# A change to a kernel

A Trainium2 kernel in raw Bass for eight cores. Each change is traced through the code before it is run; then its result is given, and at the end why.

## The inputs

From the reference program:

~~~python
kernel_name = 'mk_adj_resnorm_d2_adj_256_ad6de9'
~~~

The reference program's inputs, by name, type and shape, before any split over the cores:

~~~text
x: float32 [16, 1024, 256]
adj: float32 [16, 1024, 1024]
L0_gnn_W1: float32 [5, 256, 512]
L0_gnn_b1: float32 [5, 512]
L0_gnn_W2: float32 [5, 512, 256]
L0_gnn_b2: float32 [5, 256]
L0_gnn_fusion_w: float32 [5]
L1_gnn_w_se: float32 [3, 256]
L1_gnn_b_se: float32 [3]
L1_gnn_conv1_w: float32 [256, 256, 1]
L1_gnn_bn1_g: float32 [256]
L1_gnn_bn1_b: float32 [256]
L1_gnn_bn1_m: float32 [256]
L1_gnn_bn1_v: float32 [256]
L1_gnn_conv2_w: float32 [256, 256, 17]
L1_gnn_bn2_g: float32 [256]
L1_gnn_bn2_b: float32 [256]
L1_gnn_bn2_m: float32 [256]
L1_gnn_bn2_v: float32 [256]
L1_gnn_w_msg: float32 [256, 256]
L1_gnn_b_msg: float32 [256]
L1_gnn_w_ih: float32 [768, 512]
L1_gnn_b_ih: float32 [768]
L1_gnn_w_hh: float32 [768, 256]
L1_gnn_b_hh: float32 [768]
~~~

## The kernel

This version passes the check below. Parts that the changes do not touch are left out, as marked.

~~~python
from contextlib import ExitStack
import numpy as np
import concourse.bass as bass
from concourse import mybir
P = 128
NCORES = 8
NB, N, D = 16, 1024, 256
B = NB // NCORES
DC = D // P
NT = N // P
H2 = N // 2
DH = 512
# ... lines 13 to 17 left out
GP = 32
GR = B * GP
TAPS, PAD = 17, 8
NPAIR = (TAPS + 1) // 2
PQ = (N + 2 * PAD) // 4
HQ = PQ + 2
# ... lines 24 to 37 left out
    def sem(self, name):
        return self.ctx.enter_context(self.nc.semaphore(f"{self.tag}_{name}"))
class Region:
    def __init__(self, nc, start, size):
        self.nc, self.end, self.limit = nc, start, start + size
    def sb(self, name, shape, dt=F32):
        at = self.end
        self.end += -(-4 * int(np.prod(shape[1:])) // 32) * 32
        assert self.end <= self.limit, (name, self.end - self.limit)
        return self.nc.alloc_sbuf_tensor_at(name, shape, dt, offset=at)
# ... lines 48 to 55 left out
def whole_program(nc, t):
    with ExitStack() as ctx:
        m = Space(nc, ctx, "f")
        TAP_BYTES = 4 * DC * NPAIR * D
        STREAM_BYTES = 4 * 2 * DC * 2 * PQ
        SLOTS = 3
        at = [-(-nc.sbuf_base // 32) * 32]
        def region(size):
            at[0] += size
            return Region(nc, at[0] - size, size)
        f = Shared()
        x_place = region(2 * 4 * B * DC * N)
        xhi = f.xhi = x_place.sb("xhi", [P, B, DC, N], F32R)
        xlo = f.xlo = x_place.sb("xlo", [P, B, DC, N], F32R)
        pair_place = region(TAP_BYTES)
        pairs = Region(nc, pair_place.end, TAP_BYTES).sb("pairs", [P, DC, NPAIR, D])
        y = f.y = Region(nc, pair_place.end, TAP_BYTES).sb("y", [P, DC, B, N])
        f.ylo = pair_place.sb("ylo", [P, DC, B, N], F32R)
        w2_place = Region(nc, pair_place.end - 4 * DC * B * N, TAP_BYTES)
        f.even, f.odd = region(TAP_BYTES), region(TAP_BYTES)
        even = Region(nc, f.even.end, TAP_BYTES).sb("even", [P, DC, NPAIR, D])
        odd = Region(nc, f.odd.end, TAP_BYTES).sb("odd", [P, DC, NPAIR, D])
        f.taps = region(4 * 4 * DC * 3 * D)
        taps_place = Region(nc, f.taps.end, 4 * 4 * DC * 3 * D)
        whi = taps_place.sb("whi", [P, 2, DC * 3, D], F32R)
        wlo = taps_place.sb("wlo", [P, 2, DC * 3, D], F32R)
        f.h = region(4 * 2 * DC * 4 * HQ)
        h4 = Region(nc, f.h.end, 4 * 2 * DC * 4 * HQ).sb("h4", [P, 2 * DC, 4, HQ])
        early_at = at[0]
        f.p = region(STREAM_BYTES)
        Pt = Region(nc, f.p.end, STREAM_BYTES).sb("Pt", [P, 2 * DC, 2, PQ])
        f.stream_hi = [region(STREAM_BYTES) for _k in range(SLOTS)]
        f.stream_lo = [region(STREAM_BYTES) for _k in range(SLOTS)]
# ... lines 89 to 96 stand in the diff
        x1 = Region(nc, f.sums.end, 4 * B * NT * D).sb("x1", [P, B, NT, D])
        w1 = g.sb("w1", [P, NG, DC, DH])
        w2 = [(g if k == 0 else w2_place).sb(f"w2_{k}", [P, HC, D])[:, :, :] for k in range(NG)]
        x0T = g.sb("x0T", [P, DC, GR])
        small = g.sb("small", [GR, 2 * NG * GR + GR + 2 * NG])
        gmask, geye = [small[:, k * NG * GR:(k + 1) * NG * GR].rearrange("p (g n) -> p g n", g=NG) for k in range(2)]
        adj0, member, fw = [small[:, 2 * NG * GR + a:2 * NG * GR + b] for a, b in (
            (0, GR), (GR, GR + NG), (GR + NG, GR + 2 * NG))]
        b1 = g.sb("b1", [P, NG, HC])
        b2 = g.sb("b2", [GP, NG, D])
        A = g.sb("A", [GR, NG, GR])
        nadjT = g.sb("nadjT", [GR, NG, GR])
        deg, deg0, dsafe, dpow, dhave, dinv, ghalf = [g.sb(n, [GR, NG]) for n in (
            "deg", "deg0", "dsafe", "dpow", "dhave", "dinv", "ghalf")]
# ... lines 111 to 113 left out
        hT = Region(nc, f.taps.end + 3 * 4 * DC * 3 * D, 4 * DC * 3 * D).sb("hT", [P, NG, HC, GR])
        sup2 = Region(nc, f.taps.end + 2 * 4 * DC * 3 * D, 4 * DC * 3 * D).sb("sup2", [GR, NG, D])
# ... lines 116 to 118 left out
        w1_place = Region(nc, f.taps.end + 4 * DC * 3 * D, 4 * DC * 3 * D)
# ... lines 120 to 126 left out
        f.spare = region(nc.sbuf_usable_end // 32 * 32 - at[0])
# ... lines 128 to 130 left out
        scale = f.spare.sb("scale", [P, 2, DC])
# ... lines 132 to 147 left out
        x_st = m.sem("x1_stored")
# ... lines 149 to 173 left out
        c1 = m.sem("conv1_multiplied")
        hr = m.sem("h_ready")
        chain = m.sem("bn_chain")
        pows = m.sem("bn_powered")
        gs0 = m.sem("first_pairs_summed")
        gs = m.sem("pairs_summed")
        outer_r = m.sem("outer_taps_summed")
        mid_r = m.sem("inner_taps_ready")
        ts = m.sem("taps_summed_by_dma")
        yb = m.sem("y_begun")
        wh = m.sem("tap_hi_ready")
        wo = m.sem("tap_lo_ready")
        pr = m.sem("P_ready")
        dr0 = m.sem("D_first_half_ready")
# ... lines 188 to 193 stand in the diff
        yi = m.sem("y_set")
        ya = m.sem("y_added")
        yr = m.sem("y_ready")
        PS = (1, 0, 2)
        SUMS = [(c, j, 3 * a + max(0, k - 1)) for a, c in enumerate(PS) for k, j in enumerate((0, 3, 1, 2))]
        NS, ND = len(SUMS), 9
        ADDS = {0: (0,), 3: (1,), 1: (0, 1), 2: (0, 1)}
        START = {j: [(0, 0), (1, 1), (0, 3)] for j in (0, 1, 2)} | {3: [(1, 0), (0, 2), (1, 3)]}
        LAST_USE = [max(n for n, sm in enumerate(SUMS) if sm[2] == k) for k in range(ND)]
        OPS = [(n, odd, co) for n, sm in enumerate(SUMS) if n > 1 for odd in ADDS[sm[1]] for co in range(DC)]
# ... lines 204 to 209 stand in the diff
        UNITS = [((0,), range(4, 8), 4), ((1,), range(4, 8), 8), ((0,), range(1, 4), 11), ((1,), range(1, 4), 14),
                 ((0, 1), range(0, 1), 16)]
        NU = len(UNITS)
        X1_STORES = 16 * sum(len(u[0]) for u in UNITS)
        def span(e):
            bs, ks, _n = UNITS[e]
            return slice(bs[0], bs[-1] + 1), slice(ks[0] * P, (ks[-1] + 1) * P)
        def part_of(bank, e):
            bs, ks, _n = UNITS[e]
            return bank[:, 0:len(bs) * len(ks) * P].rearrange("p (b w) -> p b w", b=len(bs))
        def taps(c, i):
            if c == 1:
                return pairs[:].rearrange("p c k n -> p (c k) n")[:, i::3, :]
            return (even, odd)[c // 2][:].rearrange("p c k n -> p (c k) n")[:, i::3, :]
        def tap_source(n):
            c, j, _k = SUMS[n]
            return taps(c, {0: 0, 3: 2, 1: 2 if n < 4 else 0, 2: 1}[j]), j in (1, 2)
        FILLS = [(w[0], int(w[1])) for w in "U0 U1 T0 U2 U3 U4 H0 H1 S0 H2 S1 O0 H3 S2 O1 H4 S3 O2 S4 O3 O4".split()]
        ACT_FILLS = [w for w in FILLS if w[0] in "UHS"]
        def bank_of(step, k):
            return pY[FILLS.index((step, k)) % 4]
        def x_bank(e, ci):
            return pY[ci] if e in (2, 4) else pT[ci]
        def h_bank(e, c):
            return pY[2 + c] if e % 2 else pH[c]
# ... lines 235 to 240 stand in the diff
            @block.sync
            def _(sp):
                def load_x(e):
                    q, nh = e % 2, 1 - e // 2
                    sp.dma_start(x1[:, q, 4 * nh:4 * nh + 4, :], t["x"][q][:, 4 * nh:4 * nh + 4, :]).then_inc(x_ld[e], 16)
                sp.dma_start(x0T[:], t["l0_xT"]).then_inc(ld, 16)
                for k in range(NG):
                    sp.dma_start(w1[:, k], t["l0_w1"][:, k]).then_inc(w1l[k], 16)
                    if k == 0:
                        sp.dma_start(small[:], t["l0_small"]).then_inc(gl, 16)
                load_x(0)
                sp.dma_start(w1stage[:], t["conv1_w"]).then_inc(cl, 16)
                sp.dma_start(bn[:], t["bn"]).then_inc(cl, 16)
                for k in range(NG):
# ... lines 255 to 259 left out
                for i in range(DC):
                    sp.dma_start(even[:, i, :, :], t["conv2_w"][:, i, 0::2, :]).then_inc(wl, 16)
# ... lines 262 to 264 left out
                for bs, ks, ready in UNITS:
                    sp.wait_ge(x1r, ready)
                    for b in bs:
                        at = slice(ks[0], ks[-1] + 1)
                        sp.dma_start(t["x1"][b][:, at, :], x1[:, b, at, :]).then_inc(x_st, 16)
                sp.wait_ge(x_st, X1_STORES)
                nodes_late()
            @block.gpsimd
            def _(pool):
                nc.gpsimd.memset(ghalf[:, :], -0.5).then_inc(hset, 1)
                nc.gpsimd.memset(half[:, :], -0.5).then_inc(hset, 1)
                nc.gpsimd.memset(odd[:, :, NPAIR - 1, :], 0.0).then_inc(pads, 1)
                nc.gpsimd.memset(h4[:, :, :, 0:PAD // 4], 0.0).then_inc(pads, 1)
                nc.gpsimd.memset(h4[:, :, :, (PAD + N) // 4:HQ], 0.0).then_inc(pads, 1)
                pool.wait_ge(hset, 2)
                def rstd_of(ph):
                    bs, ks = PHASES[ph]
                    at = (slice(None), slice(bs[0], bs[-1] + 1), slice(ks[0], ks[-1] + 1))
                    pool.wait_ge(vep, 2 * ph + 2)
                    h = half[:, 0:len(bs) * len(ks)].rearrange("p (b k) -> p b k", b=len(bs))
# ... lines 285 to 296 stand in the diff
                rstd_of(0)
                pool.wait_ge(chain, 1)
                nc.gpsimd.tensor_tensor(bnp[:].rearrange("p a c -> p (a c)"), scale[:].rearrange("p a c -> p (a c)"),
# ... lines 300 to 311 stand in the diff
            def _(act):
                def taps_high(n):
                    src, inner = tap_source(n)
                    if n == 1:
                        act.wait_ge(gs, 1)
                        act.wait_ge(wh, 1)
                    if n >= 2:
                        act.wait_ge(c2, DC * (n - 1))
                    if inner and n < 4:
                        act.wait_ge(mid_r, n - 1)
                    elif inner and n % 4 == 2:
                        act.wait_ge(ts, 32 * (n // 4))
                    elif inner:
                        act.wait_ge(mid_r, 2 + n // 4)
                    nc.scalar.activation(whi[:, n % 2], src, ACT.Copy, scale=0.5 if inner else 1.0).then_inc(wh, 1)
                def scale_x(ph):
                    act.wait_ge(rst, 2 * ph + 2)
                    for b, k in PHASE_TILES[ph]:
                        nc.scalar.activation(x1[:, b, k, :], x1[:, b, k, :], ACT.Identity, scale=rstd[:, b, k:k + 1],
                                             bias=offset[:, b, k:k + 1]).then_inc(x1r, 1)
                def high_x(e):
                    bs, cols = span(e)
                    for ci in range(DC):
                        act.wait_ge(xt, DC * e + ci + 1)
                        nc.scalar.copy(xhi[:, bs, ci, cols], part_of(x_bank(e, ci), e)).then_inc(xhr, 1)
                def relu_h(e):
                    bs, cols = span(e)
                    at = slice((PAD + cols.start) // 4, (PAD + cols.stop) // 4)
                    for c in range(DC):
# ... lines 341 to 343 left out
                        nc.scalar.activation(h4[:, 2 * c + bs.start:2 * c + bs.stop, :, at],
                                             part_of(h_bank(e, c), e).rearrange("p b (w r) -> p b r w", r=4), ACT.Relu,
                                             scale=scale[:, 0, c:c + 1], bias=shift[:, 0, c:c + 1]).then_inc(hr, 1)
                def await_fill(step, k):
                    act.wait_ge(gm, ACT_FILLS.index((step, k)) + 1)
                    return bank_of(step, k)
                def read_sup1(k):
                    nc.scalar.copy(sup1[:, k, :], await_fill("U", k)[0:GR, :]).then_inc(gr, 1)
                def relu_group(k):
                    bank = await_fill("H", k)
                    for e in range(HC):
                        ins = nc.scalar.activation(hT[:, k, e, :], bank[:, e * GR:(e + 1) * GR], ACT.Relu,
                                                   bias=b1[:, k, e:e + 1])
                    ins.then_inc(gr, 1)
                def read_sup2(k):
                    nc.scalar.copy(sup2[:, k, :], await_fill("S", k)[0:GR, 0:D]).then_inc(gr, 1)
                read_group = {"U": read_sup1, "H": relu_group, "S": read_sup2}
                def weight_out(k):
                    act.wait_ge(orr, k + 1)
                    if k >= 3:
                        act.wait_ge(fr_g, k - 1)
                    out = fused if k == 0 else act2[:, k % 2]
                    nc.scalar.activation(out[:, :, :], pre[:, k % 2], ACT.Relu, scale=wmem[0:GP, k:k + 1]).then_inc(ar, 1)
                def high_d(k):
                    a = k % SLOTS
                    for i in range(DC):
                        if k == 0 and i == 0:
                            act.wait_ge(dr0, 1)
                        else:
# ... lines 373 to 378 stand in the diff
                    for co in range(DC):
                        act.wait_ge(c2, DC * n + co + 1)
                        nc.scalar.activation(M0[:, co, n, :], pY[2 * (n % 2) + co][:, :], ACT.Copy,
                                             scale=1.0 - 2 * n).then_inc(mr0, 1)
                def begin_y(co, b):
                    if co == b == 0:
                        act.wait_ge(wo, 4)
                    nc.scalar.activation(y[:, co, b, :], xhi[:, b, co, :].bitcast(F32), ACT.Identity,
                                         bias=shift[:, 1, co:co + 1]).then_inc(yb, 1)
                (nodes_early, bias_s, hi_rows, exps, hi_msg, hi_A, weights_high, first_gate_weights,
                 nodes_late) = nodes_scalar(act)
                act.dma_start(ident[:], t["ident"]).then_inc(il, 16)
                act.dma_start(b1[:], t["l0_b1"]).then_inc(b1l, 16)
                act.wait_ge(wm, 1)
                nc.scalar.activation(wexp[:, :], fw, ACT.Exp, bias=wmax[:, :], accum_out=wsum[:, :]).then_inc(we, 1)
                act.wait_ge(b1l, 16)
                for step, k in ACT_FILLS:
# ... lines 396 to 398 left out
                    if (step, k) == ("U", 4):
                        act.wait_ge(cl, 32)
                        nc.scalar.copy(w1hi[:], w1stage[:]).then_inc(cw, 1)
# ... lines 402 to 422 left out
                for k in range(1, SLOTS):
                    high_d(k)
                for n in range(NS):
# ... lines 426 to 431 left out
                    if n in STREAM_AT:
                        high_d(STREAM_AT[n])
# ... lines 434 to 454 left out
            def _(v):
# ... lines 456 to 458 left out
                def link(ins):
                    links[0] += 1
                    ins.then_inc(dve, 1)
                    v.wait_ge(dve, links[0])
                def norm(ph):
                    bs, ks = PHASES[ph]
                    at = (slice(None), slice(bs[0], bs[-1] + 1), slice(ks[0], ks[-1] + 1))
# ... lines 466 to 472 left out
                    nc.vector.tensor_scalar(veps[at], mv[at + (1,)], EPS, None, ALU.add).then_inc(vep, 1)
                    nc.vector.tensor_scalar(negmean[at], mv[at + (0,)], -1.0, None, ALU.mult).then_inc(vep, 1)
                def bn_coefficients():
                    v.wait_ge(cl, 32)
                    nc.vector.tensor_scalar(scale[:, :, :], bn[:, :, 3, :], EPS, None, ALU.add).then_inc(chain, 1)
                    v.wait_ge(pows, 1)
                    nc.vector.tensor_tensor(scale[:, :, :], bn[:, :, 0, :], bnp[:, :, :], ALU.mult).then_inc(chain, 1)
                    v.wait_ge(chain, 2)
                    nc.vector.tensor_tensor(shift[:, :, :], bn[:, :, 2, :], scale[:, :, :], ALU.mult).then_inc(chain, 1)
                    v.wait_ge(chain, 3)
                    nc.vector.tensor_tensor(shift[:, :, :], bn[:, :, 1, :], shift[:, :, :], ALU.subtract).then_inc(chain, 1)
                    nc.vector.tensor_scalar(minus_scale[:, :], scale[:, 1, :], -1.0, None, ALU.mult).then_inc(chain, 1)
                def low_x(e):
                    bs, cols = span(e)
                    for ci in range(DC):
                        v.wait_ge(xhr, DC * e + ci + 1)
                        nc.vector.tensor_tensor(xlo[:, bs, ci, cols], part_of(x_bank(e, ci), e), xhi[:, bs, ci, cols].bitcast(F32),
                                                ALU.subtract).then_inc(xlr, 1)
                def bias_out(k):
# ... lines 492 to 494 left out
                    nc.vector.tensor_tensor(pre[:, k % 2], bank_of("O", k)[0:GP, :].rearrange("p (b d) -> p b d", b=B),
                                            b2[:, k, :].unsqueeze(1).to_broadcast([GP, B, D]), ALU.add).then_inc(orr, 1)
                def add_out(k):
# ... lines 498 to 502 left out
                    nc.vector.tensor_tensor(fused[:, :, :], fused[:, :, :], act2[:, k % 2], ALU.add).then_inc(fr_g, 1)
                def sum_pairs(i):
                    nc.vector.tensor_tensor(taps(1, i), taps(0, i), taps(2, i), ALU.add).then_inc(gs, 1)
                def outer_taps(a):
# ... lines 507 to 509 left out
                    v.wait_ge(wo, 4 * a + 1)
                    nc.vector.tensor_tensor(taps(c, 0), taps(c, 0), taps(c, 2), ALU.add).then_inc(outer_r, 1)
                def low_d(k):
                    a = k % SLOTS
                    for i in range(DC):
                        v.wait_ge(dh, DC * k + i + 1)
                        ch = slice(2 * i, 2 * i + 2)
                        nc.vector.tensor_tensor(Dlo[:, a, ch, :, 0:DW], Dt[:, a, ch, :, 0:DW],
                                                Dhi[:, a, ch, :, 0:DW].bitcast(F32), ALU.subtract).then_inc(dl, 1)
                def inner_difference(a):
                    c = PS[a]
                    v.wait_ge(ts, 32 * a)
                    nc.vector.scalar_tensor_tensor(taps(c, 1), taps(c, 1), -2.0, taps(c, 0), ALU.mult, ALU.add).then_inc(mid_r, 1)
                def inner_taps(a, minus):
                    c = PS[a]
                    if minus:
                        v.wait_ge(mid_r, 2 * a + 1)
                    else:
                        v.wait_ge(outer_r, a + 1)
                        v.wait_ge(wo, 4 * a + 2)
                    nc.vector.tensor_tensor(taps(c, 1 if minus else 2), taps(c, 0), taps(c, 1),
                                            ALU.subtract if minus else ALU.add).then_inc(mid_r, 1)
                def taps_low(n):
                    src, inner = tap_source(n)
                    v.wait_ge(wh, n + 1)
                    if inner:
                        nc.vector.scalar_tensor_tensor(wlo[:, n % 2], src, 0.5, whi[:, n % 2].bitcast(F32),
                                                       ALU.mult, ALU.subtract).then_inc(wo, 1)
                    else:
                        nc.vector.tensor_tensor(wlo[:, n % 2], src, whi[:, n % 2].bitcast(F32), ALU.subtract).then_inc(wo, 1)
                def stream(k):
                    c, j, a = PS[k // 3], k % 3, k % SLOTS
                    to = Dt[:, a]
                    if j == 0 and c == 0:
                        nc.vector.tensor_tensor(Pt[:, :, :, :], h4[:, :, 0::2, 0:PQ], h4[:, :, 1::2, 0:PQ], ALU.subtract).then_inc(pr, 1)
                        v.wait_ge(pr, 1)
                    if j == 0 and c == 2:
                        v.wait_ge(dr, 6)
                        nc.vector.tensor_tensor(Pt[:, :, 0, :], h4[:, :, 2, 0:PQ], h4[:, :, 1, 0:PQ], ALU.subtract).then_inc(pr, 1)
                        nc.vector.tensor_tensor(Pt[:, :, 1, :], h4[:, :, 0, 1:PQ + 1], h4[:, :, 3, 0:PQ], ALU.subtract).then_inc(pr, 1)
                        v.wait_ge(pr, 3)
                    S = h4[:, :, 1::2, :] if c == 1 else Pt[:, :, :, :]
                    lo, hi = slice(0, DW), slice(1, DW + 1)
                    if k >= SLOTS:
                        v.wait_ge(c2, DC * (LAST_USE[k - SLOTS] + 1))
                    if k == 0:
                        for i in range(DC):
                            v.wait_ge(hr, DC * (NU - 1) + i + 1)
                            ch = slice(2 * i, 2 * i + 2)
                            nc.vector.tensor_tensor(to[:, ch, :, lo], S[:, ch, :, lo], S[:, ch, :, hi],
                                                    ALU.subtract).then_inc((dr0, dr)[i], 1)
                        low_d(0)
                    elif j == 0:
                        nc.vector.tensor_tensor(to[:, :, :, lo], S[:, :, :, lo], S[:, :, :, hi], ALU.subtract).then_inc(dr, 1)
                    elif j == 1:
                        nc.vector.tensor_tensor(to[:, :, 0, lo], S[:, :, 1, lo], S[:, :, 0, hi], ALU.add)
                        nc.vector.tensor_tensor(to[:, :, 1, lo], S[:, :, 0, hi], S[:, :, 1, hi], ALU.add).then_inc(dr, 1)
                    else:
                        nc.vector.tensor_tensor(to[:, :, 0, lo], S[:, :, 0, hi], S[:, :, 1, lo], ALU.subtract)
                        nc.vector.tensor_tensor(to[:, :, 1, lo], S[:, :, 1, hi], S[:, :, 0, hi], ALU.subtract).then_inc(dr, 1)
                def y_part(co, p, odd):
                    return y[:, co, :, :].rearrange("p b (w r) -> p b w r", r=4)[:, :, :, 2 * odd + p]
                def sums(n, ops=slice(None)):
# ... lines 573 to 578 stand in the diff
                    for odd, co in [(odd, co) for odd in ADDS[j] for co in range(DC)][ops]:
                        at = OPS.index((n, odd, co))
                        v.wait_ge(c2, DC * n + co + 1)
                        if at > 1:
                            v.wait_ge(sr, at - 1)
                        minus = j == 3 or (j == 2 and odd)
                        bank = pY[2 * (n % 2) + co][:, :]
                        if c == 2:
                            view = y_part(co, 1, odd)
                            nc.vector.scalar_tensor_tensor(
                                view, bank.rearrange("p (b w) -> p b w", b=B),
                                minus_scale[:, co:co + 1] if minus else scale[:, 1, co:co + 1], view,
                                ALU.mult, ALU.add).then_inc(sr, 1)
                            continue
                        so_far = M0 if c == 0 and j in (0, 3) else to
                        nc.vector.tensor_tensor(to[:, co, odd, :], so_far[:, co, odd, :], bank,
                                                ALU.subtract if minus else ALU.add).then_inc(sr, 1)
                def add_up(p, co):
                    v.wait_ge(yi, 16 * B * DC)
                    v.wait_ge(sr, OPS_TO[7 if p == 0 else 3])
                    for odd in range(2):
                        view = y_part(co, p, odd)
                        ins = nc.vector.scalar_tensor_tensor(
                            view, (Y0, M0)[p][:, co, odd, :].rearrange("p (b w) -> p b w", b=B), scale[:, 1, co:co + 1], view,
                            ALU.mult, ALU.add)
                    ins.then_inc(ya, 1)
# ... lines 605 to 608 left out
                def last_sums(n):
                    if n < 4:
                        sums(NS - 1, slice(n, n + 1))
# ... lines 612 to 618 left out
                link(nc.vector.tensor_tensor(A[:], A[:], geye, ALU.add))
                link(nc.vector.tensor_reduce(deg[:, :], A[:], axis=AX, op=ALU.add))
                link(nc.vector.tensor_scalar(deg0[:, :], deg[:, :], 0.0, None, ALU.is_equal))
                link(nc.vector.tensor_tensor(dsafe[:, :], deg[:, :], deg0[:, :], ALU.add))
                link(nc.vector.tensor_scalar(dhave[:, :], deg0[:, :], -1.0, 1.0, ALU.mult, ALU.add))
# ... lines 624 to 657 left out
                nc.vector.tensor_tensor(x1[0:GN, :, 0, :], x1[0:GN, :, 0, :], fused[0:GN], ALU.add).then_inc(fadd, 1)
# ... lines 659 to 662 left out
                nc.vector.tensor_tensor(taps(1, 0), taps(0, 0), taps(2, 0), ALU.add).then_inc(gs0, 1)
                low_x(2)
                low_x(3)
                v.wait_ge(gs0, 1)
                nc.vector.tensor_copy(whi[:, 0], tap_source(0)[0]).then_inc(wh, 1)
                low_x(4)
                taps_low(0)
                v.wait_ge(pads, 3)
                stream(0)
                sum_pairs(2)
                v.wait_ge(gs, 1)
                taps_low(1)
                sum_pairs(1)
                outer_taps(0)
# ... lines 677 to 684 stand in the diff
                    if n > 2:
                        sums(n - 1)
                    if n in (7, 8):
                        add_up(1, n - 7)
                    if n == NS - 2:
                        operands(0, 0)
                    if 1 <= n < NS - 1:
                        taps_low(n + 1)
                    if n == NS - 3:
# ... lines 694 to 700 stand in the diff
                    if n == 2:
                        nodes_early()
                    if n == NS - 2:
                        operands(0, 1)
                    if n >= NS - 2:
                        add_up(0, n - NS + 2)
                low_msg(0, 0)
                mask(0, 0)
                low_msg(0, 1)
                mask(0, 1)
                low_msg(0, 2)
                mask(0, 2)
                for k in range(3, NT // 2 + 1):
                    low_msg(0, k)
# ... lines 715 to 718 left out
            def _(pe):
                def transposes(e):
                    bs, ks, ready = UNITS[e]
                    pe.wait_ge(x1r, ready)
                    for ci in range(DC):
                        if e == 2:
                            pe.wait_ge(orr, NG)
                        elif e:
                            pe.wait_ge(xlr, DC * max(0, e - 2) + ci + 1)
                        for at, (b, k) in enumerate((b, k) for b in bs for k in ks):
                            ins = nc.tensor.transpose(x_bank(e, ci)[:, at * P:(at + 1) * P],
                                                      x1[:, b, k, ci * P:(ci + 1) * P], ident[:, :])
                        ins.then_inc(xt, 1)
                def conv1(e):
# ... lines 733 to 735 left out
                    for c in range(DC):
# ... lines 737 to 740 left out
                        cs = slice(c * P, (c + 1) * P)
# ... lines 742 to 744 left out
                def await_read(step, k):
                    if step == "T":
                        pe.wait_ge(nt, 1)
                    elif step == "O":
                        pe.wait_ge(orr, k + 1)
                    else:
                        pe.wait_ge(gr, ACT_FILLS.index((step, k)) + 1)
                def bank_free(step, k):
                    fill = FILLS.index((step, k))
                    if fill >= 4:
                        await_read(*FILLS[fill - 4])
                def transpose_adj(k):
                    pe.wait_ge(il, 16)
                    pe.wait_ge(an, 1)
                    for k in range(NG):
                        ins = nc.tensor.transpose(bank_of("T", 0)[0:GR, k * GR:(k + 1) * GR], A[:, k, :], ident[0:GR, 0:GR])
                    ins.then_inc(tr, 1)
                def project(k):
                    pe.wait_ge(w1l[k], 16)
                    bank_free("U", k)
                    for c in range(DC):
                        ins = nc.tensor.matmul(bank_of("U", k)[0:GR, :], x0T[:, c, :], w1[:, k, c, :],
                                               start=c == 0, stop=c == DC - 1)
                    ins.then_inc(gm, 1)
                def hidden(k):
# ... lines 770 to 772 left out
                    for e in range(HC):
                        ins = nc.tensor.matmul(bank_of("H", k)[:, e * GR:(e + 1) * GR], sup1[:, k, e * P:(e + 1) * P],
                                               nadjT[:, k, :], start=True, stop=True)
                    ins.then_inc(gm, 1)
                def support(k):
# ... lines 778 to 780 left out
                    for e in range(HC):
                        ins = nc.tensor.matmul(bank_of("S", k)[0:GR, 0:D], hT[:, k, e, :], w2[k][:, e, :],
                                               start=e == 0, stop=e == HC - 1)
                    ins.then_inc(gm, 1)
                def group_out(k):
                    await_read("S", k)
                    bank_free("O", k)
                    for b in range(B):
                        ins = nc.tensor.matmul(bank_of("O", k)[0:GP, b * D:(b + 1) * D], nadjT[:, k, b * GP:(b + 1) * GP],
                                               sup2[:, k, :], start=True, stop=True)
                    ins.then_inc(om, 1)
                def conv2(n):
                    c, j, k = SUMS[n]
                    a = k % SLOTS
                    pe.wait_ge(wo, n + 1)
                    if n in (2, 3):
                        pe.wait_ge(mr0, DC * (n - 1))
                    elif n >= 4:
                        pe.wait_ge(sr, OPS_TO[n - 2])
                    for ci in range(DC):
                        if n == NS - 1 and ci == 1:
# ... lines 802 to 808 stand in the diff
                                if (c, j, L) == (2, 3, 2):
                                    continue
                                par, at = START[j][L]
                                cols = [d[:, a, 2 * ci:2 * ci + 2, par, at:at + H2 // 2] for d in (Dhi, Dlo)]
                                cs = slice(co * P, (co + 1) * P)
                                steps.append((whi[:, n % 2, 3 * ci + L, cs], wlo[:, n % 2, 3 * ci + L, cs], cols[0], cols[1]))
                            ins = products(nc, pY[2 * (n % 2) + co][:, :].rearrange("p (b w) -> p b w", b=B), steps,
                                           start=ci == 0, stop=ci == DC - 1)
                            if ci == DC - 1:
                                ins.then_inc(c2, 1)
                pe.wait_ge(ld, 16)
                fill = {"U": project, "T": transpose_adj, "H": hidden, "S": support, "O": group_out}
                for step, k in FILLS:
                    fill[step](k)
# ... lines 823 to 847 left out
def nodes_stage(nc, t, m, f):
# ... lines 849 to 865 left out
    wmstg = Region(nc, f.spare.end, 2048).sb("wmstg", [P, DC, D])
    bmsg = f.spare.sb("bmsg", [P, 2 * D])
    msgh = f.even.sb("msgh", [P, NT, D], F32R)
    msgl = f.even.sb("msgl", [P, NT, D], F32R)
    outt = f.even.sb("outt", [P, 2, D])
    mt_ = f.h.sb("mt", [P, 2, 2 * D])
    ss = f.h.sb("ss", [SK, 2, H2])
    vhi = f.h.sb("vhi", [LR, H2])
    vlo = f.h.sb("vlo", [LR, H2])
    vt = f.h.sb("vt", [LR, 2, H2])
    Lr = f.p.sb("Lr", [LR, N], F32R)
    Rr = f.p.sb("Rr", [LR, N], F32R)
    adj = f.odd.sb("adj", [P, 4, H2])
    E = f.odd.sb("E", [P, 4, H2])
    x1 = f.odd.sb("n_x1", [P, 2, D])
    Ahi = f.stream_lo[0].sb("Ahi", [P, 3, H2], F32R)
    gn = f.stream_lo[0].sb("gn", [P, 2 * D])
    Alo = f.stream_hi[0].sb("Alo", [P, 3, H2], F32R)
    rz = f.stream_hi[0].sb("rz", [P, 2 * D])
    stage_c = Region(nc, f.stream_lo[1].end, 2 * 4 * W3)
    mhi = f.stream_lo[1].sb("mhi", [P, 2, DC, H2], F32R)
    stage_a = Region(nc, f.stream_hi[1].end, 2 * 4 * W3)
    chi = f.stream_hi[1].sb("chi", [P, 2, DC, H2], F32R)
    stage_b = Region(nc, f.stream_hi[2].end, 2 * 4 * W3)
    th = f.stream_hi[2].sb("th", [P, 2 * D])
    n_arg, nn, old, new, res, upd = [f.stream_hi[2].sb(n, [P, D]) for n in ("n_arg", "nn", "old", "new", "res", "upd")]
    mlo = f.stream_lo[2].sb("mlo", [P, 2, DC, H2], F32R)
    places = [r.sb(f"wstg{k}", [P, W3])[:, :] for k, r in enumerate((stage_a, stage_a, stage_c, stage_c, stage_b, stage_b))]
    wihh = f.taps.sb("wihh", [P, XK, 3 * D], F32R)
    wihl = f.taps.sb("wihl", [P, XK, 3 * D], F32R)
    whhh = f.sums.sb("whhh", [P, DC, 3 * D], F32R)
    whhl = f.sums.sb("whhl", [P, DC, 3 * D], F32R)
    gate_b = f.sums.sb("gate_b", [P, 4 * D])
# ... lines 899 to 903 left out
    wo = m.sem("n_weights_lo")
# ... lines 905 to 970 left out
    def shares(eng, ops, b, k):
# ... lines 972 to 975 left out
        ops.tensor_scalar(old[:, :], th[:, D:2 * D], 0.5, 1.5, ALU.mult, ALU.add).then_inc(old_s, 1)
        ops.tensor_scalar(new[:, :], th[:, D:2 * D], -0.5, 0.5, ALU.mult, ALU.add).then_inc(new_r, 1)
# ... lines 978 to 985 left out
    def sync(sp):
# ... lines 987 to 989 left out
        def load_adj(b, n):
# ... lines 991 to 993 left out
            sp.dma_start(adj[:, n % 4, :], t["adjT"][b][:, k, h * H2:(h + 1) * H2]).then_inc(al[n % 4], 16)
# ... lines 995 to 1001 left out
        def body(b):
            gates, nxt = b > 0, b + 1 < B
            for n in range(STEPS):
# ... lines 1005 to 1007 left out
                elif n + 4 < STEPS:
                    load_adj(b, n + 4)
                elif nxt:
# ... lines 1011 to 1025 left out
        def late():
            sp.wait_ge(wo, NM)
# ... lines 1028 to 1050 left out
    def gpsimd(pool):
# ... lines 1052 to 1054 left out
        def split_c(b, h):
            pool.wait_ge(ch_r, 2 * b + h + 1)
            at = slice(h * H2, (h + 1) * H2)
            nc.gpsimd.tensor_tensor(f.ylo[:, :, b, at], y[:, :, b, at], chi[:, h].bitcast(F32), ALU.subtract).then_inc(cl_r, 1)
# ... lines 1059 to 1083 left out
    def scalar(act):
        def weights_high(n):
            _s, place, hi, _l = WTS[n]
            act.wait_ge(wl[n], 16)
            nc.scalar.copy(hi, place).then_inc(wh, 1)
        def bias_s(b):
            if first(b):
                act.wait_ge(ld, 48)
                act.wait_ge(hs, 1)
            for h in range(2):
                act.wait_ge(s_m, 2 * b + h + 1)
                if not first(b):
                    act.wait_ge(v_m, 2 * b - 1 + h)
                nc.scalar.activation(ss[0:SR, h, :], pP[h][0:SR, :], ACT.Identity, bias=bse[:, :]).then_inc(s_r, 1)
        def hi_rows(b, h):
            act.wait_ge(v_m, 2 * b + h + 1)
            if not (first(b) and h == 0):
                act.wait_ge(lr_r, 4 * b + 2 * h)
            nc.scalar.copy(vhi[:, :].bitcast(F32R), pP[h][0:LR, :]).then_inc(vh_r, 1)
# ... lines 1103 to 1108 stand in the diff
        def exps(b, n):
            act.wait_ge(d_m, STEPS * b + n + 1)
            if first(b) and n == 0:
                act.wait_ge(f.taps_split, f.NS)
            if not (first(b) and n < 4):
                act.wait_ge(alo_r, STEPS * b + n - 3)
            nc.scalar.activation(E[:, n % 4], pD[n % 2][:, :], ACT.Exp).then_inc(e_r, 1)
        def hi_A(b, n):
            act.wait_ge(a_r, STEPS * b + n + 1)
            if first(b) and n == 0:
                act.wait_ge(f.multiplied, DC * (f.NS - 2))
            if n >= 3:
                act.wait_ge(av, STEPS * b + n - 2)
            elif not first(b):
                act.wait_ge(av, STEPS * b)
            nc.scalar.copy(Ahi[:, n % 3], E[:, n % 4]).then_inc(ah_r, 1)
        def hi_c(b, h):
            act.wait_ge(f.y_ready, DC * (b + 1))
            if first(b):
                act.wait_ge(wo, NM + DC)
            else:
                act.wait_ge(gn_m, 2 * (NT * (b - 1) + NT // 2 * (h + 1)))
            nc.scalar.copy(chi[:, h], y[:, :, b, h * H2:(h + 1) * H2]).then_inc(ch_r, 1)
        def hi_n(b, h):
# ... lines 1133 to 1135 left out
            for c in range(DC):
                nc.scalar.copy(mhi[:, h, c, :], pN[c][:, :]).then_inc(nh_r, 1)
        def tanh_rz(g_b, g_k):
# ... lines 1139 to 1142 left out
            nc.scalar.activation(th[:, :], rz[:, :], ACT.Tanh, scale=0.5).then_inc(th_r, 1)
# ... lines 1144 to 1195 left out
    def vector(v):
        def weights_low(n):
            _s, place, hi, lo = WTS[n]
            v.wait_ge(wh, n + 1)
            nc.vector.tensor_tensor(lo, place, hi.bitcast(F32), ALU.subtract).then_inc(wo, 1)
        def operands(b, h):
            sl = slice(h * H2, (h + 1) * H2)
            v.wait_ge(vh_r, 2 * b + h + 1)
            nc.vector.tensor_tensor(vlo[:, :], pP[h][0:LR, :], vhi[:, :], ALU.subtract).then_inc(vl_r, 1)
            nc.vector.tensor_scalar(vt[:, 0, :], vhi[:, :], rows[:, 0:1], rows[:, 2:3], ALU.mult, ALU.add).then_inc(vt_r, 1)
            nc.vector.tensor_scalar(vt[:, 1, :], vhi[:, :], rows[:, 3:4], rows[:, 5:6], ALU.mult, ALU.add).then_inc(vt_r, 1)
# ... lines 1207 to 1210 left out
            nc.vector.scalar_tensor_tensor(Lr[:, sl], vlo[:, :], rows[:, 1:2], vt[:, 0, :], ALU.mult, ALU.add).then_inc(lr_r, 1)
            nc.vector.scalar_tensor_tensor(Rr[:, sl], vlo[:, :], rows[:, 4:5], vt[:, 1, :], ALU.mult, ALU.add).then_inc(lr_r, 1)
# ... lines 1213 to 1219 left out
        def low_msg(b, k):
            if first(b) and k == 0:
                v.wait_ge(mb, 32)
            if k < NT // 2:
# ... lines 1224 to 1226 left out
                nc.vector.tensor_tensor(mt_[:, k % 2, :], pP[k % 2][:, :], bmsg[:, :], ALU.add).then_inc(mg_t, 1)
# ... lines 1228 to 1241 left out
        def bias_rz(g_b, g_k):
# ... lines 1243 to 1246 left out
            nc.vector.tensor_tensor(rz[:, :], gate_banks(g_b, g_k)[0], gate_b[:, 0:2 * D], ALU.add).then_inc(rz_r, 1)
        def arg_n(g_b, g_k):
# ... lines 1249 to 1251 left out
            nc.vector.tensor_tensor(gn[:, 0:D], hidden, gate_b[:, 3 * D:4 * D], ALU.add).then_inc(gn_r, 1)
            v.wait_ge(gn_r, g + 1)
            v.wait_ge(th_r, g + 1)
            nc.vector.scalar_tensor_tensor(gn[:, 0:D], th[:, 0:D], 1.0, gn[:, 0:D], ALU.add, ALU.mult).then_inc(tt1, 1)
            v.wait_ge(tt1, g + 1)
            nc.vector.scalar_tensor_tensor(gn[:, 0:D], gn[:, 0:D], 0.5, gate_b[:, 2 * D:3 * D], ALU.mult, ALU.add).then_inc(tt2, 1)
            v.wait_ge(gn_m, 2 * g + 2)
            v.wait_ge(tt2, g + 1)
            nc.vector.tensor_tensor(n_arg[:, :], inputs, gn[:, 0:D], ALU.add).then_inc(na_r, 1)
        def update(g_b, g_k):
# ... lines 1262 to 1269 left out
            nc.vector.tensor_tensor(res[:, :], upd[:, :], old[:, :], ALU.add).then_inc(g_r, 1)
# ... lines 1271 to 1276 left out
            nc.vector.tensor_scalar(veps[:, :], mv[:, 1:2], EPS, None, ALU.add).then_inc(g_v, 1)
# ... lines 1278 to 1284 left out
        def body(b, last_sums):
            gates, nxt = b > 0, b + 1 < B
            for n in range(STEPS):
# ... lines 1288 to 1294 left out
                if first(b) and n == 7:
                    v.wait_ge(gb, 48)
                    nc.vector.tensor_tensor(gate_b[:, 0:2 * D], gate_b[:, 0:2 * D], gn[:, :], ALU.add).then_inc(bs, 1)
# ... lines 1298 to 1333 left out
    def tensor(pe):
        def multiply_s(b):
            if first(b):
                pe.wait_ge(wo, NM)
                pe.wait_ge(ld, 48)
            for h in range(2):
                sl = slice(h * H2, (h + 1) * H2)
# ... lines 1341 to 1349 left out
        def multiply_msg(b, pair):
# ... lines 1351 to 1354 left out
            for k in (2 * pair, 2 * pair + 1):
                ins = products(nc, pP[pair % 2][:, k % 2 * D:(k % 2 + 1) * D], [
                    (xhi[:, b, c, k * P:(k + 1) * P], xlo[:, b, c, k * P:(k + 1) * P], wmh[:, c, :], wml[:, c, :])
                    for c in range(DC)])
            ins.then_inc(mg_m, 1)
        def dist(b, n):
# ... lines 1361 to 1365 left out
            nc.tensor.matmul(pD[n % 2][:, :], Lr[:, k * P:(k + 1) * P], Rr[:, h * H2:(h + 1) * H2],
                             start=True, stop=True).then_inc(d_m, 1)
        def gather(b, n):
# ... lines 1369 to 1375 left out
            for c in range(DC):
                cs = slice(c * P, (c + 1) * P)
                ins = products(nc, pN[c][:, :], [(msgh[:, k, cs], msgl[:, k, cs], Ahi[:, a], Alo[:, a])],
                               start=k == 0, stop=k == NT - 1)
            ins.then_inc(av, 1)
        def operands(g_b, g_k):
            h, k = divmod(g_k, NT // 2)
            cs, ns = slice(k * P, (k + 1) * P), slice(g_k * P, (g_k + 1) * P)
# ... lines 1384 to 1386 left out
        def gate_rz(g_b, g_k):
            h, k = divmod(g_k, NT // 2)
            xs, xin = operands(g_b, g_k)
            cols = slice(0, 2 * D)
            bank = gate_banks(g_b, g_k)[0]
            if first(g_b) and g_k == 0:
                pe.wait_ge(wo, NW)
# ... lines 1394 to 1404 left out
        def gate_n(g_b, g_k):
            xs, xin = operands(g_b, g_k)
            cols = slice(2 * D, 3 * D)
# ... lines 1408 to 1507 left out
def kernel(**inputs):
# ... lines 1509 to 1512 left out
    for core in range(NCORES):
        share = slice(core * B, (core + 1) * B)
# ... lines 1515 to 1524 left out
~~~

## The check

Each version is built for the chip and then run in the instruction-level simulator with its race detector on. The run must end, and the outputs must be finite and agree with the reference within bounds. A version can fail by a data race, a semaphore race, a deadlock, NaN or inf, wrong values, a read of memory that it has not written, or a refusal by the build. The simulator fills memory that was never written with NaN and refuses most reads of bytes that still belong to an earlier tile.

## Change 1, to the kernel above

~~~diff
--- before.py
+++ after.py
@@ -89,8 +89,12 @@
         Dhi = Region(nc, f.stream_hi[0].end, SLOTS * STREAM_BYTES).sb("Dhi", [P, SLOTS, 2 * DC, 2, PQ], F32R)
         Dt = Region(nc, f.stream_lo[0].end, SLOTS * STREAM_BYTES).sb("Dt", [P, SLOTS, 2 * DC, 2, PQ])
         Dlo = Region(nc, f.stream_lo[0].end, SLOTS * STREAM_BYTES).sb("Dlo", [P, SLOTS, 2 * DC, 2, PQ], F32R)
-        f.sums = region(2 * 4 * DC * 2 * H2)
+        f.sums = region(2 * 4 * DC * 2 * H2 + 128)
         sums_place = Region(nc, f.sums.end, 2 * 4 * DC * 2 * H2)
+        minus_hi_place = Region(nc, f.sums.end + 4 * DC * 2 * H2, STREAM_BYTES)
+        minus_hi_early = minus_hi_place.sb("minus_hi_early", [P, 2 * DC, 2, PQ], F32R)
+        minus_hi_late = [Region(nc, f.even.end + k * STREAM_BYTES, STREAM_BYTES).sb(f"minus_hi_late{k}", [P, 2 * DC, 2, PQ], F32R)
+                         for k in range(2)]
         M0 = sums_place.sb("M0", [P, DC, 2, H2])
         Y0 = sums_place.sb("Y0", [P, DC, 2, H2])
         g = Region(nc, early_at, f.sums.end - early_at)
@@ -188,6 +192,8 @@
         dr = m.sem("D_ready")
         dh = m.sem("D_hi_ready")
         dl = m.sem("D_lo_ready")
+        mh = m.sem("minus_D_hi_ready")
+        dd = m.sem("D_lo_by_dma")
         c2 = m.sem("conv2_multiplied")
         mr0 = m.sem("M_first_ready")
         sr = m.sem("sums_ready")
@@ -204,6 +210,9 @@
         OPS_TO = [sum(o[0] <= n for o in OPS) for n in range(NS)]
         STREAM_AT = {LAST_USE[k - SLOTS] + 1: k for k in range(SLOTS, ND)}
         DW = PQ - 1
+        LO_BY_DMA = [1, 2, 3, 4, 5, 7, 8]
+        def minus_hi(k):
+            return minus_hi_early if k < 6 else minus_hi_late[k - 7]
         PHASES = [((0,), range(4, 8)), ((1,), range(4, 8)), ((0, 1), range(1, 4)), ((0, 1), range(0, 1))]
         PHASE_TILES = [[(b, k) for b in bs for k in ks] for bs, ks in PHASES]
         TILES_TO = [sum(len(p) for p in PHASE_TILES[:n + 1]) for n in range(len(PHASES))]
@@ -235,6 +244,7 @@
         def all_groups(x):
             return x[:, :].unsqueeze(2).to_broadcast([GR, NG, GR])
         f.NS, f.ND, f.pY, f.pT, f.pH = NS, ND, pY, pT, pH
+        f.lo_by_dma, f.LO_BY_DMA = dd, 16 * len(LO_BY_DMA)
         f.taps_split, f.multiplied, f.streams, f.y_added, f.y_ready = wo, c2, dr, ya, yr
         nodes_sync, nodes_gpsimd, nodes_scalar, nodes_vector, nodes_tensor = nodes_stage(nc, t, m, f)
         with nc.Block() as block:
@@ -285,12 +295,17 @@
                     nc.gpsimd.tensor_tensor(rstd[at], veps[at], h, ALU.pow).then_inc(rst, 1)
                     pool.wait_ge(rst, 2 * ph + 1)
                     nc.gpsimd.tensor_tensor(offset[at], negmean[at], rstd[at], ALU.mult).then_inc(rst, 1)
-                def sum_taps(a):
+                def sum_taps(a, second):
                     c = PS[a]
-                    pool.wait_ge(wo, 4 * a + 1)
-                    pool.dma_start(taps(c, 0), taps(c, 1), accum_op=ALU.add).then_inc(ts, 16)
-                    pool.wait_ge(ts, 32 * a - 16)
-                    pool.dma_start(taps(c, 0), taps(c, 2), accum_op=ALU.add).then_inc(ts, 16)
+                    if second:
+                        pool.wait_ge(ts, 32 * a - 16)
+                    else:
+                        pool.wait_ge(wo, 4 * a + 1)
+                    pool.dma_start(taps(c, 0), taps(c, 1 + second), accum_op=ALU.add).then_inc(ts, 16)
+                def low_d(k):
+                    pool.wait_ge(mh, LO_BY_DMA.index(k) + 1)
+                    pool.dma_start(Dlo[:, k % SLOTS, :, :, 0:DW].bitcast(F32), minus_hi(k)[:, :, :, 0:DW].bitcast(F32),
+                                   accum_op=ALU.add).then_inc(dd, 16)
                 nodes_early, nodes_late = nodes_gpsimd(pool)
                 pool.wait_ge(dve, 5)
                 nc.gpsimd.tensor_tensor(dpow[:, :], dsafe[:, :], ghalf[:, :], ALU.pow).then_inc(pw, 1)
@@ -300,12 +315,20 @@
                                         half[:, 0:2 * DC], ALU.pow).then_inc(pows, 1)
                 for ph in range(1, 4):
                     rstd_of(ph)
-                sum_taps(1)
+                for k in range(1, 4):
+                    low_d(k)
+                sum_taps(1, 0)
+                low_d(4)
+                sum_taps(1, 1)
+                low_d(5)
                 for co in range(DC):
                     for b in range(B):
                         pool.wait_ge(yb, B * co + b + 1)
                         pool.dma_start(y[:, co, b, :], xlo[:, b, co, :].bitcast(F32), accum_op=ALU.add).then_inc(yi, 16)
-                sum_taps(2)
+                sum_taps(2, 0)
+                low_d(7)
+                sum_taps(2, 1)
+                low_d(8)
                 nodes_early()
                 nodes_late()
             @block.scalar
@@ -373,6 +396,19 @@
                             act.wait_ge(dr, k + 1)
                         ch = slice(2 * i, 2 * i + 2)
                         nc.scalar.copy(Dhi[:, a, ch, :, 0:DW], Dt[:, a, ch, :, 0:DW]).then_inc(dh, 1)
+                    if k not in LO_BY_DMA:
+                        return
+                    at = LO_BY_DMA.index(k)
+                    if k == 1:
+                        act.wait_ge(x_st, X1_STORES)
+                    elif k < 6:
+                        act.wait_ge(dd, 16 * at)
+                    elif k == 7:
+                        act.wait_ge(wo, 8)
+                    for i in range(DC):
+                        ch = slice(2 * i, 2 * i + 2)
+                        ins = nc.scalar.activation(minus_hi(k)[:, ch, :, 0:DW], Dt[:, a, ch, :, 0:DW], ACT.Copy, scale=-1.0)
+                    ins.then_inc(mh, 1)
                 def first_sums(n):
                     if n == 0:
                         act.wait_ge(x_st, X1_STORES)
@@ -573,6 +609,8 @@
                     c, j, _k = SUMS[n]
                     if n == 2:
                         v.wait_ge(mr0, 2 * DC)
+                    if n == 4:
+                        v.wait_ge(dd, 16 * 5)
                     if c == 2:
                         v.wait_ge(ya, DC)
                     to = Y0 if c == 0 else M0
@@ -677,8 +715,6 @@
                 v.wait_ge(gs, 2)
                 for k in range(1, SLOTS):
                     stream(k)
-                for k in range(1, SLOTS):
-                    low_d(k)
                 inner_taps(0, 0)
                 inner_taps(0, 1)
                 for n in range(NS):
@@ -694,7 +730,7 @@
                         square_s(0)
                     if n in STREAM_AT:
                         stream(STREAM_AT[n])
-                    if n in STREAM_AT:
+                    if n in STREAM_AT and STREAM_AT[n] not in LO_BY_DMA:
                         low_d(STREAM_AT[n])
                     if n in (5, 9):
                         inner_difference(n // 4)
@@ -802,7 +838,10 @@
                             dist(0, 2)
                             for pair in range(2, 4):
                                 multiply_msg(0, pair)
-                        pe.wait_ge(dl, DC * k + ci + 1)
+                        if k in LO_BY_DMA:
+                            pe.wait_ge(dd, 16 * LO_BY_DMA.index(k) + 16)
+                        else:
+                            pe.wait_ge(dl, DC * (k // 6) + ci + 1)
                         for co in range(DC):
                             steps = []
                             for L in range(3):
@@ -1103,6 +1142,7 @@
         def hi_msg(b, k):
             if first(b) and k == 0:
                 act.wait_ge(f.taps_split, 8)
+                act.wait_ge(f.lo_by_dma, f.LO_BY_DMA)
             act.wait_ge(mg_t, 4 * b + k + 1)
             high = msgh[:, 2 * k:2 * k + 2, :].rearrange("p a b -> p (a b)")
             nc.scalar.activation(high, mt_[:, k % 2, :], ACT.Relu).then_inc(mg_h, 1)
~~~

### Trace

1. The hunks in order.
 - Buffers: `f.sums` grows by 128 bytes. `minus_hi_early` is placed at its offset 8192, and two `minus_hi_late` buffers are placed in `f.even`.
 - Semaphores: `mh` and `dd` are new.
 - Tables: `LO_BY_DMA = [1, 2, 3, 4, 5, 7, 8]` and `minus_hi(k)` are new, and `f` exports `dd` with its total, 112.
 - Pool: `sum_taps` is split in two and `low_d(k)` is an accumulating DMA into `Dlo`. Both are interleaved with the y additions.
 - Scalar: `high_d` also writes -D into `minus_hi(k)` and increments `mh`.
 - Vector: `sums(4)` waits `dd` 80, and `low_d` remains only for k = 0 and 6.
 - PE: `conv2` waits `dd` or a renumbered `dl`.
 - Nodes: `hi_msg` waits `dd` 112.

2. Sizes. PQ = 260, so STREAM_BYTES = 4·2·2·2·260 = 8320. `minus_hi_early` spans 8192 to 16512 of `f.sums`, whose size is 16384 + 128 = 16512, so it fits. The two late buffers take 16640 bytes of TAP_BYTES = 4·2·9·256 = 18432. `f.spare` starts 128 bytes later. Its total cannot be formed because its contents are left out, and the growth is small.

3. Does the early buffer overwrite live data? It covers `Y0` and the b = 1 half of `x1`. For k = 1 the scalar engine runs `act.wait_ge(x_st, X1_STORES)`, so every store of x1 has landed. The transposes that read x1 are behind `xt`, which `high_x` waited for earlier. Y0 is first written by `sums(4)`, since `to = Y0 if c == 0`, and that now has `v.wait_ge(dd, 16 * 5)`. Indices 0 to 4 are k = 1..5, so all readers of the early buffer are finished. Closed.

4. Do the late buffers overwrite live taps? `even` holds the c = 0 taps, used by n = 4..7. For k = 7 the scalar engine waits `wo` 8, which is `taps_low(7)` done. Its own `taps_high(7)` precedes that through `wh`. k = 8 follows on the same engine in the other buffer. `msgh` starts at `even` too, and `hi_msg` waits `dd` for 112, the sum of all seven DMAs. Closed.

5. Stream schedule. LAST_USE = 1, 2, 3, 5, 6, 7, 9, 10, 11. STREAM_AT therefore maps 2→3, 3→4, 4→5, 6→6, 7→7 and 8→8. Vector increments `dl` twice for k = 0 and twice for k = 6. PE waits `DC * (k // 6) + ci + 1`, which is 1, 2 and then 3, 4. These agree. Dhi visibility for the DMA slots runs through `dh` writes, then the last activation's `mh`, Pool's wait, and `dd`.

6. Slot hazards. The DMA adds -Dhi into `Dlo`, whose bytes Vector wrote as `Dt`. Scalar reads Dt for both copies before `mh`, on a strict FIFO engine. `stream(k)` reuses a slot after `c2` of the last use, and that conv2 is behind `dd`, or behind `dl` where the last user was k = 0. Only columns 0:259 are used: START's largest offset, 3, plus 256 is 259. Values: rounding -D gives -Dhi, so the sum is D - Dhi.

7. Legality. The DMA accumulates from GpSimd with both sides viewed as F32, so there is no cast, and the Trainium skill on DMA allows accumulation only there. The destination has at most 128·8 = 1024 runs. Matmul then reads these bytes as F32R although the last writer wrote F32. The Trainium skill does not say whether the build objects to that, so this stays a doubt.

8. Deadlock? Pool's order is k = 1, 2, 3, first half of tap sum 1, k = 4, second half, k = 5, the y adds, first half of tap sum 2, k = 7, second half, k = 8. The first half of tap sum 1 needs `wo` 5 (`taps_low(4)`, Vector n = 3). `low_d(4)` needs `high_d(4)`, whose stream is issued at n = 3. `low_d(5)` needs stream 5 at n = 4, before `sums(4)` at n = 5. `taps_high(6)` wants `ts` 32, which needs `mh` 4 from n = 3. `taps_high(10)` wants `ts` 64, which needs `mh` 6 from n = 7. `low_d(8)` needs `mh` 7 from n = 8. `low_msg`, which feeds `hi_msg`, follows the Vector loop. No printed cycle appears. The placement of scalar `taps_high` and `begin_y` in the loop is left out.

9. The count on `dd`. Seven DMAs share it, and each wait must name one certain set of finished DMAs. k = 1 to 5: the scalar engine waits `dd` 16·at (16, 32, 48, 64) before writing the one early buffer and raising `mh`. DMA 2 is therefore issued only after DMA 1's full 16, and so on up to k = 5. PE waits of 16, 32, ..., 80 are each exact.

10. k = 7 has no `dd` wait of its own, only `wo` 8. Vector reaches `taps_low(7)` at n = 6, after `sums(4)` at n = 5 waited for 80. Hence `wo` ≥ 8 implies `dd` ≥ 80, and DMA 7 starts from a settled 80. Closed.

11. k = 8: the printed branches `if k == 1`, `elif k < 6`, `elif k == 7` give it none. `high_d(8)` waits `dr` 9. `stream(8)` behind it waited `c2` 16, which is conv2(7), whose stream is k = 5. On Pool, between DMA 7 and DMA 8 stand `sum_taps(2, 1)`, whose wait is `ts` 48, and the wait `mh` 7. `ts` 48 is completed by the DMA of `sum_taps(2, 0)`, issued before DMA 7. None of these depends on DMA 7 having landed. The first wait on `dd` that does is conv2(10)'s, and neither `c2` 16 nor `mh` 7 depends on conv2(10).

12. So DMAs 7 and 8 may both be in flight on `dd`. conv2(10) waits 16·5 + 16 = 96, meaning 80 plus all of DMA 7. Increments of DMA 8 can fill that count while some of DMA 7's engines are unfinished. The Trainium skill on DMA describes exactly this for two DMAs in flight on one semaphore, and states that issue on the same queue does not order completion. Would another wait protect conv2(10)? Its `wo` 11 covers the taps, which pass through `ts` 64. That counts only tap DMAs, though the last of them is behind DMA 7 on Pool's queue. Its `sr` wait, `OPS_TO[8]`, covers only sums up to n = 8. Whether `ts` 64 closes it stays a doubt.

13. Can timing hide it? DMA 7 is issued around Vector's n = 7 and DMA 8 a whole conv2 later, so DMA 7 will normally have landed and the values would come out right. The detector looks at ordering, and the wait for 96, unless `ts` 64 closes it, can be met by increments of two unordered DMAs.

14. Weighing. Buffers, sizes, counts and the deadlock order close. The F32 write read as F32R is an unresolved build doubt. The likely fault is the wait at 96 on `dd` with DMAs 7 and 8 unordered. A semaphore race is expected. A pass remains possible if the detector accepts the completed order of the run.

Verdict before the run: it fails with a semaphore race (chance of passing: 40 in 100).

### Result

The version read memory that it had not written, or went out of bounds.

~~~text
RuntimeError: Attempt to read data for sbuf tensor Dlo_62 (id: 19) accessed memory that's potentially conflicting with
  - Dt_61 (line 47, 
~~~

## Trying a fix

The message, cut after "line 47", says that a read through Dlo_62 met bytes still held by Dt_61. `Dt` and `Dlo` are two tensors at one address. `stream(k)` writes D through `Dt`. The old Vector `low_d` read `Dt` and only wrote `Dlo`, but the change's Pool `low_d` accumulates into `Dlo`, and an accumulate first reads its destination. The first such read is for k = 1. The repair must give D and its low part one tensor: aiming the DMA at `Dt` alone would move the refusal to conv2's read of `Dlo`. So `Dt` becomes an F32 view of `Dlo`, and the matmuls keep their F32R tensor. Step 12's doubt on `dd` is met too: Pool waits for every earlier accumulate on `dd` before it issues the next.

~~~diff
--- before.py
+++ after.py
@@ -88,6 +88,6 @@
         f.stream_lo = [region(STREAM_BYTES) for _k in range(SLOTS)]
         Dhi = Region(nc, f.stream_hi[0].end, SLOTS * STREAM_BYTES).sb("Dhi", [P, SLOTS, 2 * DC, 2, PQ], F32R)
-        Dt = Region(nc, f.stream_lo[0].end, SLOTS * STREAM_BYTES).sb("Dt", [P, SLOTS, 2 * DC, 2, PQ])
         Dlo = Region(nc, f.stream_lo[0].end, SLOTS * STREAM_BYTES).sb("Dlo", [P, SLOTS, 2 * DC, 2, PQ], F32R)
+        Dt = Dlo[:, :, :, :, :].bitcast(F32)
         f.sums = region(2 * 4 * DC * 2 * H2 + 128)
         sums_place = Region(nc, f.sums.end, 2 * 4 * DC * 2 * H2)
@@ -305,4 +305,6 @@
                 def low_d(k):
                     pool.wait_ge(mh, LO_BY_DMA.index(k) + 1)
+                    if k > 1:
+                        pool.wait_ge(dd, 16 * LO_BY_DMA.index(k))
                     pool.dma_start(Dlo[:, k % SLOTS, :, :, 0:DW].bitcast(F32), minus_hi(k)[:, :, :, 0:DW].bitcast(F32),
                                    accum_op=ALU.add).then_inc(dd, 16)
@@ -576,5 +578,5 @@
                 def stream(k):
                     c, j, a = PS[k // 3], k % 3, k % SLOTS
-                    to = Dt[:, a]
+                    to = Dt[:, a, :, :, :]
                     if j == 0 and c == 0:
                         nc.vector.tensor_tensor(Pt[:, :, :, :], h4[:, :, 0::2, 0:PQ], h4[:, :, 1::2, 0:PQ], ALU.subtract).then_inc(pr, 1)
~~~

The accumulate now reads the tensor that `stream` wrote, at unchanged addresses. Pool waits for 96 before DMA 8, so its increments cannot fill conv2(10)'s count; these waits concern only Pool's own earlier DMAs and close no printed cycle. The main risk is that the build or the simulator objects to F32 Vector writes in a tensor that matmuls read as F32R. A left-out wait or a hidden overlap of the new buffers is a smaller risk. A pass is somewhat likelier than not. Chance of passing: 60 in 100.

The patched version was refused by the build.

~~~text
DOES NOT COMPILE: [INTERNAL_ERROR] [NCC_INLA001] Unhandled exception with message: === BIR verification failed ===
Reason: Instruction output is consumed by FP32r matmult I-2513 but is not rounded to FP32r
Instruction: I-1300
Opcode: TensorTensor
Instruction Source: (TensorTensor: I-1300)Source Kernel "kernel:"File "kernel.py",line 597
Output index: 0
Argument AP:
Access Pattern: [[6240,128],[260,4],[1,259]]
Offset: 0
Memory Location: {Dlo_61}@SB<0,179200>(128x24960)#Internal DebugInfo: <Dlo_61||[128, 3, 4, 2, 260]>
[cut]
~~~

### A second try, on top of the first

The first try's patch fell short: it cured the split ownership at a price that the build refuses. The message, cut after its memory location, names TensorTensor I-1300, with output offset 0 in `Dlo_61`. Its 4 rows of 259 are `stream(0)`'s first write, two batch items by two parities. That write is F32, while matmult I-2513 consumes the same location as FP32r. So `Dt` must stay a separate F32 tensor, and the value that the accumulate finds in `Dlo` must have been written there, rounded, by an engine. The change had built with the accumulating DMA into `Dlo`, so the two addends can trade places. Scalar copies D unrounded into the extra buffer, then writes -Dhi over `Dt` through F32R `Dlo`, and the DMA adds D. The sum and the semaphore counts stay the same, and the first try's `dd` wait stays.

~~~diff
--- before.py
+++ after.py
@@ -88,6 +88,6 @@
         f.stream_lo = [region(STREAM_BYTES) for _k in range(SLOTS)]
         Dhi = Region(nc, f.stream_hi[0].end, SLOTS * STREAM_BYTES).sb("Dhi", [P, SLOTS, 2 * DC, 2, PQ], F32R)
+        Dt = Region(nc, f.stream_lo[0].end, SLOTS * STREAM_BYTES).sb("Dt", [P, SLOTS, 2 * DC, 2, PQ])
         Dlo = Region(nc, f.stream_lo[0].end, SLOTS * STREAM_BYTES).sb("Dlo", [P, SLOTS, 2 * DC, 2, PQ], F32R)
-        Dt = Dlo[:, :, :, :, :].bitcast(F32)
         f.sums = region(2 * 4 * DC * 2 * H2 + 128)
         sums_place = Region(nc, f.sums.end, 2 * 4 * DC * 2 * H2)
@@ -410,5 +410,6 @@
                     for i in range(DC):
                         ch = slice(2 * i, 2 * i + 2)
-                        ins = nc.scalar.activation(minus_hi(k)[:, ch, :, 0:DW], Dt[:, a, ch, :, 0:DW], ACT.Copy, scale=-1.0)
+                        nc.scalar.copy(minus_hi(k)[:, ch, :, 0:DW].bitcast(F32), Dt[:, a, ch, :, 0:DW])
+                        ins = nc.scalar.activation(Dlo[:, a, ch, :, 0:DW], Dt[:, a, ch, :, 0:DW], ACT.Copy, scale=-1.0)
                     ins.then_inc(mh, 1)
                 def first_sums(n):
~~~

Every compute write into `Dlo` is F32R again, and the accumulate reads bytes that Scalar wrote through `Dlo`, so both messages should go. Scalar reads `Dt` twice before it overwrites the same channels, and `mh` rises only after the last write. New risks are the in-place activation, a rounding that differs between `Dhi` and `Dlo`, and races in the left-out schedule that the earlier failures hid. The arithmetic and counts close, so a pass is more likely than not. Chance of passing: 66 in 100.

The patched version passed the check.

The run confirms the exchanged addends and the rounded write; no chip ran it. The patch cures the fault: D and -Dhi really change buffers. It adds one Scalar copy per channel block, so two for each k in `LO_BY_DMA`. The first try's "The repair must give D and its low part one tensor" was false: here `Dt` and `Dlo` stay two tensors. Of the new `dd` waits only k = 8's adds order, and conv2(10) does not need it. "must have been written there, rounded, by an engine" is too strong: change 1 built with an F32 DMA write into `Dlo`.

## Why change 1 failed

An accumulating DMA reads its destination, as the Trainium skill's DMA page says, and the check ties a read to the tensor that last wrote the bytes. Before the change Vector's write under `Dlo` preceded PE's reads. The build wants TensorTensor outputs in a matmul's FP32r tensor rounded. Only the checker objects to the reported read: `dr`, then `mh`, order the accesses at identical addresses, so a chip would find D (not run).

The trace in hindsight. Step 6 missed the fault. It wrote "The DMA adds -Dhi into `Dlo`, whose bytes Vector wrote as `Dt`" and closed on the arithmetic. The check's own text, a read of "bytes that still belong to an earlier tile", beside the two declarations at `f.stream_lo[0].end`, answers the question of ownership that it left open. Step 7 came near but treated the destination as a target, not as a read. Its doubt did not hold for the DMA, since change 1 was built; the build applied such a rule to Vector's F32 write only after the first try.

The first run stopped at the ownership fault, and the patched version has Pool's wait, so no run shown tells whether the detector agrees. The forecast of a semaphore race was therefore not what failed the change. The skill's warning about two DMAs on one semaphore stands where no other wait covers the first DMA.

To carry over. When a plain write becomes an accumulating DMA into one of two tensors that share bytes, treat the destination as a read and find the earlier write made under that same tensor's name.
